# A change to a kernel

A Trainium2 kernel in Tile for eight cores. Each change is traced through the code before it is run; then its result is given, and at the end why.

## The inputs

From the reference program:

~~~python
kernel_name = 'mk_adj_resnorm_d2_adj_r2_251bb5'
~~~

The reference program's inputs, by name, type and shape, before any split over the cores:

~~~text
x: bfloat16 [64, 128, 256]
adj: bfloat16 [64, 128, 128]
L0_gnn_W: bfloat16 [256, 512]
L1_gnn_W1: bfloat16 [512, 256]
L1_gnn_b1: bfloat16 [512]
L1_gnn_gamma: bfloat16 [512]
L1_gnn_beta: bfloat16 [512]
L1_gnn_W2: bfloat16 [256, 512]
L1_gnn_b2: bfloat16 [256]
~~~

## The kernel

This version passes the check below.

~~~python
import concourse.bass as bass
import concourse.tile as tile
from concourse import mybir
from concourse.libnrt import (
    PhysicalAddress,
    get_dma_mask_from_physical,
    logical_to_physical_core_id,
)
BF = mybir.dt.bfloat16
F32 = mybir.dt.float32
ALU = mybir.AluOpType
ACTF = mybir.ActivationFunctionType
AX = mybir.AxisListType
PE, ACT, DVE, POOL = "pe", "act", "dve", "pool"
NG = 8
P = 128
ROUNDS = [(g,) for g in range(8)]
GROUPS = [(0, 1), (2, 3), (4, 5), (6, 7)]
R = len(ROUNDS)
SHIFT = 1.0 / 32
LOADS = [
    ('a', 0), ('x', 0, 1), ('w',), ('wcol',), ('w1',), ('a', 1), ('b1',), ('cols',), ('w2',), ('x', 1,
    3), ('a', 2), ('x', 3, 5), ('a', 3), ('x', 5, 8), ('b2',)]
ON_ACT = (1, 3, 5)
SCHEDULE = """
deg:0:D: h:0:D: dgx:0:D: dgr:0:D: an:0:D: wt:1:P:0 atr:0:P:1 w1m::A: wte:1:D: wt:0:P:2 ate:0:A: b1s::D: deg:1:D:
htt:0:P:3 wte:0:A: A:0,0:P:4 w1n::D: h:1:D: dgx:1:D: w1s::G: coe::D: dgr:1:D: hte:0:A: cb::D: w2t::P:5 Ae:0,0:A:
an:1:G: dd:0:P:6 w1t::P:7 A:1,0:P:0 dm:0:D: w2e::A: B:0,0:P:1 w1e::A: dmr:0:D: deg:2:D: Ae:1,0:A: BW::G: dr:0:D:
atr:1:P:2 h:2:D: dgx:2:D: w2m::P:3 hd:0:A: htb:0:G: rr:0,0:D: B:1,0:P:4 dgr:2:D: w2c::D: ate:1:A: an:2:G:
hdt:0:P:5 bn:0,0:D: A:2,0:P:7 w2q::A: hde:0:A: rr:1,0:D: BX::G: A:3,0:P:6 Ae:2,0:A: pp:0:P:0 ba:0,0:D: hte:1:D:
atr:2:P:1 bn:1,0:D: sq:0:A: dd:1:P:2 B:2,0:P:3 ppe:0:A: ate:2:D: rs:0:D: Ae:3,0:A: ba:1,0:D: dm:1:D: x1:0:D:
A:4,0:P:5 sq:1:A: A:5,0:P:4 rr:2,0:D: Ae:4,0:A: C:0:P:7 B:3,0:P:1 rs:1:D: dmr:1:D: bn:2,0:D: Ce:0:A: B:4,0:P:0
dr:1:D: Ae:5,0:A: x1:1:D: hd:1:G: rr:3,0:D: D:0,0:P:6 C:1:P:3 htb:1:G: ba:2,0:D: deg:3:D: D:0,1:P:5 De:0,0:A:
hdt:1:P:7 bn:3,0:D: sq:2:A: B:5,0:P:2 hs:0,0:G: Ce:1:A: dgx:3:D: rs:2:D: hde:1:D: De:0,1:A: V:0,0,0:P:4 hte:2:D:
hs:0,1:A: ba:3,0:D: pp:1:P:1 mn:2:D: rr:4,0:D: V:0,0,1:P: x1:2:A: D:1,0:P:6 dgr:3:D: b2x::D: S:0,0:P: an:3:G:
bn:4,0:D: ppe:1:A: D:1,1:P:3 De:1,0:A: dd:2:P:7 ms:0,0:D: C:2:P:5 ba:4,0:D: rr:5,0:D: De:1,1:A: xp:1:G:
atr:3:P:0 V:1,0,0:P:1 sq:3:A: dm:2:D: nv:0,0:D: Ce:2:A: dmr:2:D: V:1,0,1:P: rs:3:D: hs:1,1:G: ate:3:D: hs:1,0:A:
F0:1:P:6 dr:2:D: D:2,0:P:3 mn:3:D: h:3:D: sq2:0:A: htb:2:D: A:6,0:P:2 hd:2:G: x1:3:A: D:2,1:P:5 rs2:0:D:
bn:5,0:D: De:2,0:A: A:7,0:P:0 xp:2:G: Ve:0,0:D: sq:4:A: hdt:2:P:7 C:3:P:3 De:2,1:A: xp:0:D: S:1,0:P: V:2,0,0:P:4
Ae:6,0:A: hde:2:D: hs:2,0:G: ms:1,0:D: F0:0:P:5 hte:3:D: F:0:P: pp:2:P:7 Ce:3:A: rs:4:D: V:2,0,1:P: nv:1,0:D:
hs:2,1:G: fs:0,0:D: Ae:7,0:A: B:6,0:P:2 mn:4:D: ba:5,0:D: fa:0,0:D: xp:3:G: ppe:2:A: D:3,0:P:3 sq2:1:A:
rr:6,0:D: S:2,0:P: x1:4:A: D:3,1:P:0 rs2:1:D: ms:2,0:D: dd:3:P:7 Ve:1,0:D: B:7,0:P:2 De:3,0:A: xp:4:G: sq:5:A:
nv:2,0:D: dm:3:D: fq:0:A: F:1:P: bn:6,0:D: hs:3,0:A: C:4:P:3 V:3,0,0:P:1 fs:1,0:D: De:3,1:A: fr:0:D: Ce:4:A:
rs:5:D: ba:6,0:D: hs:3,1:G: V:3,0,1:P: fn:0:D: mn:5:D: sq2:2:A: dmr:3:D: F0:3:P:0 fa:1,0:D: x1:5:A: rr:7,0:D:
D:4,1:P:3 dr:3:D: S:3,0:P: rs2:2:D: fo:0,0:A: bn:7,0:D: D:4,0:P:2 hd:3:G: C:5:P:7 Ve:2,0:D: fq:1:A: F0:2:P:5
De:4,0:A: X:0:G: ms:3,0:D: fr:1:D: F:2:P: ba:7,0:D: De:4,1:A: nv:3,0:D: hdt:3:P:4 htb:3:G: hs:4,0:D: V:4,0,0:P:2
Ce:5:A: fo:1,0:D: V:4,0,1:P: hde:3:A: hs:4,1:G: D:5,0:P:3 sq:6:A: fs:2,0:D: pp:3:P:7 sq2:3:A: D:5,1:P:4 rs:6:D:
De:5,0:A: X:1:G: fa:2,0:D: rs2:3:D: F0:4:P:6 x1:6:D: ppe:3:A: S:4,0:P: V:5,0,0:P:3 hs:5,0:G: fq:2:A: ms:4,0:D:
sq:7:A: Ve:3,0:D: C:6:P:7 De:5,1:A: xp:6:G: fr:2:D: Ce:6:A: rs:7:D: nv:4,0:D: F:3:P: fn:2:D: V:5,0,1:P:
hs:5,1:A: x1:7:D: xp:5:G: D:6,0:P:1 sq2:4:A: fs:3,0:D: S:5,0:P: fo:2,0:A: D:6,1:P:4 rs2:4:D: xp:7:G: ms:5,0:D:
C:7:P:7 De:6,0:A: fa:3,0:D: Ve:4,0:D: F0:5:P:5 fq:3:A: V:6,0,0:P:1 nv:5,0:D: De:6,1:A: X:2:G: hs:6,0:D: F0:6:P:2
Ce:7:A: fr:3:D: F:4:P: hs:6,1:D: V:6,0,1:P: sq2:5:A: fn:3:D: fs:4,0:D: D:7,0:P:4 fo:3,0:A: rs2:5:D: D:7,1:P:7
fa:4,0:D: Ve:5,0:D: De:7,0:A: S:6,0:P: X:3:G: fq:4:A: ms:6,0:D: V:7,0,0:P:0 De:7,1:A: hs:7,0:G: nv:6,0:D: F:5:P:
fr:4:D: F0:7:P:4 sq2:6:A: fn:4:D: V:7,0,1:P: fs:5,0:D: hs:7,1:A: fo:4,0:A: rs2:6:D: S:7,0:P: fa:5,0:D: Ve:6,0:D:
fq:5:A: ms:7,0:D: X:4:G: F:6:P: fr:5:D: nv:7,0:D: fn:5:D: fs:6,0:D: sq2:7:A: fo:5,0:A: rs2:7:D: fa:6,0:D:
Ve:7,0:D: fq:6:A: X:5:G: fr:6:D: F:7:P: fn:6:D: fs:7,0:D: fo:6,0:A: fa:7,0:D: X:6:G: fq:7:A: fr:7:D: fo:7,0:D:
X:7:G:
"""
def plan():
    eng = {"P": PE, "A": ACT, "D": DVE, "G": POOL}
    done = []
    for word in SCHEDULE.split():
        f = word.split(":")
        done.append((f[0], tuple(int(k) for k in f[1].split(",") if k), eng[f[2]], [int(k) for k in f[3].split(",") if k]))
    return done
def input_shard_spec():
    ax = ("core_a", "core_b", "hbm")
    return {"x": (ax, None, None), "adj": (ax, None, None), "L1_gnn_W1": (ax, None), "L1_gnn_b1": (ax,),
            "L1_gnn_W2": (ax, None)}
def route(arm):
    rank = arm.logical % 8
    zero = logical_to_physical_core_id(arm.logical - rank, arm.node_id_4, trn_type="TRN2")
    pa = PhysicalAddress.from_phys(zero)
    mask = 0
    if rank:
        mask = get_dma_mask_from_physical(arm.pa.phys, zero)
    return rank, pa, mask
def kernel(tc, ins, outs):
    nc = tc.nc
    x, adj = ins["x"], ins["adj"]
    W, W1, W2 = ins["L0_gnn_W"], ins["L1_gnn_W1"], ins["L1_gnn_W2"]
    b1, gam, bet, b2 = ins["L1_gnn_b1"], ins["L1_gnn_gamma"], ins["L1_gnn_beta"], ins["L1_gnn_b2"]
    out = outs[0]
    V, S, T, G = nc.vector, nc.scalar, nc.tensor, nc.gpsimd
    with (
        tc.sbuf_pool(name="const", bufs=1) as cp,
        tc.psum_pool(name="p1", bufs=1) as p1,
    ):
        a_sb = cp.tile([P, NG, P], BF, name="a_sb")
        x_sb = cp.tile([P, NG, 256], BF, name="x_sb")
        w_sb = cp.tile([P, 2, 512], BF, name="w_sb")
        w1_sb = cp.tile([64, 256], BF, name="w1_sb")
        w2_sb = cp.tile([32, 512], BF, name="w2_sb")
        wcol = cp.tile([P, NG], BF, name="wcol")
        colh = cp.tile([P, 2, 4], BF, name="colh")
        b1r = cp.tile([64, 1], BF, name="b1r")
        b2r = cp.tile([P, 256], BF, name="b2r")
        b2h = cp.tile([P, 256], BF, name="b2h")
        ones = cp.tile([P, 256], BF, name="ones")
        V.memset(ones[:], 1.0)
        ar = adj[:, :, :].rearrange("g i j -> i g j")
        xr = x[:, :, :].rearrange("g n f -> n g f")
        for k, what in enumerate(LOADS):
            e = nc.scalar if k in ON_ACT else nc.sync
            if what[0] == "a":
                g = GROUPS[what[1]]
                e.dma_start(out=a_sb[:, g[0]:g[-1] + 1], in_=ar[:, g[0]:g[-1] + 1])
            elif what[0] == "x":
                e.dma_start(out=x_sb[:, what[1]:what[2]], in_=xr[:, what[1]:what[2]])
            elif what[0] == "w":
                e.dma_start(out=w_sb[:], in_=W[:, :].rearrange("(k p) f -> p k f", p=P))
            elif what[0] == "w1":
                e.dma_start(out=w1_sb[:], in_=W1[:, :])
            elif what[0] == "w2":
                e.dma_start(out=w2_sb[:], in_=W2[:, :])
            elif what[0] == "b1":
                e.dma_start(out=b1r[:], in_=b1[:].unsqueeze(1))
            elif what[0] == "b2":
                e.dma_start(out=b2r[:], in_=b2[:].partition_broadcast(P))
            elif what[0] == "wcol":
                e.dma_start(out=wcol[:], in_=adj[:, 0, :].rearrange("g j -> j g"))
            else:
                for n_, v_ in enumerate((gam, bet)):
                    e.dma_start(out=colh[:, n_], in_=v_[:].rearrange("(j p) -> p j", p=P))
        act0 = cp.tile([P, 1], F32, name="act0")
        S.activation(act0[:], ones[:, 0:1], ACTF.Sqrt)
        eps = cp.tile([P, 1], F32, name="eps")
        V.memset(eps[:], 1e-5)
        shift = cp.tile([P, 1], F32, name="shift")
        V.memset(shift[:], SHIFT)
        ident = cp.tile([P, P], BF, name="ident")
        G.memset(ident[:], 0.0)
        G.affine_select(out=ident[:], in_=ident[:], compare_op=ALU.not_equal, fill=1.0,
                        base=0, pattern=[[-1, P]], channel_multiplier=1)
        rhs = cp.tile([P, NG, 2, P], BF, name="rhs")
        V.tensor_copy(rhs[:, :, 0], ident[:].unsqueeze(1).broadcast_to([P, NG, P]))
        hhb = [cp.tile([P, 4, len(gs), P], BF, name=f"hh{i}") for i, gs in enumerate(ROUNDS)]
        hsq = [cp.tile([P, 4, len(gs), P], BF, name=f"hsq{i}") for i, gs in enumerate(ROUNDS)]
        ident2 = cp.tile([P, P], BF, name="ident2")
        G.tensor_scalar(ident2[:], ident[:], 2.0, None, ALU.mult)
        order = plan()
        B_ = {}
        banks = []
        def ps(key, shape, dt=F32):
            B_[key] = t_ = p1.tile(shape, dt, tag=f"k{banks.pop(0)}", name="ps_" + str(key[0]))
            return t_
        def sb(name, shape, dt=BF):
            B_[name] = t_ = cp.tile(shape, dt, name="_".join(str(k) for k in name))
            return t_
        def bc(ap, k):
            return ap.unsqueeze(2).broadcast_to([P, ap.shape[1], k])
        def copy(e, o, i):
            if e == ACT:
                S.copy(o, i)
            elif e == DVE:
                V.tensor_copy(o, i)
            else:
                G.tensor_copy(o, i)
        def scaled(e, o, i, s, n):
            if e == POOL:
                G.tensor_tensor(o, i, bc(s, P), ALU.mult)
            elif e == ACT:
                for g in range(n):
                    S.mul(o[:, g], i[:, g], s[:, g:g + 1])
            else:
                for g in range(n):
                    V.tensor_scalar_mul(o[:, g], i[:, g], s[:, g:g + 1])
        h = cp.tile([P, NG, P], BF, name="h")
        hT = cp.tile([P, NG, P], BF, name="hTm")
        hTB = cp.tile([P, NG, P], BF, name="hTB")
        hTD = cp.tile([P, NG, P], BF, name="hTD")
        pT = cp.tile([P, NG, P], BF, name="pT")
        def sl(q):
            return slice(GROUPS[q][0], GROUPS[q][-1] + 1)
        def ln(q):
            return len(GROUPS[q])
        def f_deg(e, q):
            V.tensor_reduce(sb(("deg", q), [P, ln(q)], F32)[:], a_sb[:, sl(q)], axis=AX.X, op=ALU.add)
        def f_h(e, q):
            V.tensor_scalar(h[:, sl(q)], a_sb[:, sl(q)], 0.0, None, ALU.not_equal)
        def f_dgx(e, q):
            d = B_["deg", q]
            V.tensor_scalar_max(d[:], d[:], 1e-6)
        def f_dgr(e, q):
            d = B_["deg", q]
            V.reciprocal(d[:], d[:])
        def f_an(e, q):
            scaled(e, sb(("an", q), [P, ln(q), P])[:], a_sb[:, sl(q)], B_["deg", q][:], ln(q))
        def f_atr(e, q):
            tp = ps(("at", q), [P, ln(q), P], BF)
            for g in range(ln(q)):
                T.transpose(tp[:, g], B_["an", q][:, g], ident[:])
        def f_ate(e, q):
            copy(e, rhs[:, sl(q), 1], B_["at", q][:])
        def f_htt(e, q):
            tp = ps(("ht", q), [P, ln(q), P], BF)
            for i, g in enumerate(GROUPS[q]):
                T.transpose(tp[:, i], h[:, g], ident[:])
        def f_hte(e, q):
            if ("ht", q) in B_:
                copy(e, hT[:, sl(q)], B_["ht", q][:])
            else:
                V.tensor_scalar(hT[:, sl(q)], rhs[:, sl(q), 1], 0.0, None, ALU.not_equal)
        def f_dd(e, q):
            sp = ps(("sp", q), [P, 2, 8])
            for i, g in enumerate(GROUPS[q]):
                T.matmul(sp[:, 0, i:i + 1], h[:, g], ones[:, 0:1], start=True, stop=True)
                T.matmul(sp[:, 1, i:i + 1], hT[:, g], wcol[:, g:g + 1], start=True, stop=True)
        def f_dm(e, q):
            V.tensor_scalar_max(sb(("dm", q), [P, 2, ln(q)], F32)[:], B_["sp", q][:, :, 0:ln(q)], 1e-30)
        def f_dmr(e, q):
            d = B_["dm", q]
            V.reciprocal(d[:], d[:])
        def f_dr(e, q):
            V.scalar_tensor_tensor(sb(("dr", q), [P, 2, ln(q)], F32)[:], B_["sp", q][:, :, 0:ln(q)], 0.0,
                                   B_["dm", q][:], ALU.is_gt, ALU.mult)
        def f_htb(e, q):
            scaled(e, hTB[:, sl(q)], hT[:, sl(q)], B_["dr", q][:, 0], ln(q))
        def f_hd(e, q):
            scaled(e, sb(("hds", q), [P, ln(q), P])[:], h[:, sl(q)], B_["dr", q][:, 1], ln(q))
        def f_hdt(e, q):
            tp = ps(("hd", q), [P, ln(q), P], BF)
            for g in range(ln(q)):
                T.transpose(tp[:, g], B_["hds", q][:, g], ident[:])
        def f_hde(e, q):
            copy(e, hTD[:, sl(q)], B_["hd", q][:])
        def f_pp(e, q):
            tp = ps(("pp", q), [P, ln(q), P])
            for i, g in enumerate(GROUPS[q]):
                T.matmul(tp[:, i], hTB[:, g], hTD[:, g], start=True, stop=True)
        def f_ppe(e, q):
            copy(e, pT[:, sl(q)], B_["pp", q][:])
        wT = cp.tile([P, 4, 256], BF, name="wT")
        pay1 = cp.tile([P, 64, 2], BF, name="pay1")
        wall1 = cp.tile([P, 8, 128], BF, name="wall1")
        w1T = wall1[:].rearrange("p r (o k) -> p (r o) k", k=2)
        pay = cp.tile([P, 164], BF, name="pay")
        wall = cp.tile([P, 8, 164], BF, name="wall")
        w2p = pay[:, 0:132].rearrange("p (j o) -> p j o", o=33)
        V.memset(w2p[:, :, 32:33], 1.0 / 512)
        c512 = cp.tile([P, 1], BF, name="c512")
        V.memset(c512[:], 1.0 / 512)
        w2r = cp.tile([P, 4, 32], BF, name="w2r")
        cols = cp.tile([P, 8], F32, name="cols")
        colb = cp.tile([P, 8], BF, name="colb")
        w1s = cp.tile([64, 256], BF, name="w1s")
        w1m = cp.tile([64, 1], F32, name="w1m")
        b1c = cp.tile([64, 1], F32, name="b1c")
        def f_wt(e, half):
            tp = ps(("wt", half), [P, 2, 2, P], BF)
            for k in range(2):
                for o in range(2):
                    kk = 2 * half + k
                    T.transpose(tp[:, k, o], w_sb[:, o, kk * P:(kk + 1) * P], ident[:])
        def f_wte(e, half):
            copy(e, wT[:, 2 * half:2 * half + 2], B_["wt", half][:])
        def f_w1m(e):
            S.activation(w1s[:], w1_sb[:], ACTF.Identity, accum_out=w1m[:])
        def f_b1s(e):
            V.tensor_scalar(b1c[:], b1r[:], 1.0 / 256 / SHIFT, None, ALU.mult)
        def f_w1n(e):
            V.scalar_tensor_tensor(w1m[:], w1m[:], -1.0 / 256, b1c[:], ALU.mult, ALU.add)
        def f_b2x(e):
            V.tensor_scalar(b2h[:], b2r[:], 0.5, None, ALU.mult)
        def f_w1s(e):
            if e == ACT:
                S.activation(w1s[:], w1_sb[:], ACTF.Identity, bias=w1m[:])
            elif e == POOL:
                G.tensor_tensor(w1s[:], w1_sb[:], w1m[:].broadcast_to([64, 256]), ALU.add)
            else:
                V.tensor_scalar(w1s[:], w1_sb[:], w1m[:], None, ALU.add)
        def f_w1t(e):
            tp = ps(("w1t",), [P, 2, 64], BF)
            for k in range(2):
                T.transpose(tp[:, k], w1s[:, k * P:(k + 1) * P], ident[0:64, 0:64])
        def f_w1e(e):
            copy(e, pay1[:].rearrange("p o k -> p k o"), B_["w1t",][:])
        def f_coe(e):
            copy(e, cols[:], colh[:].rearrange("p k j -> p (k j)"))
        def f_cb(e):
            V.tensor_scalar(colb[:, 0:4], cols[:, 0:4], 1.0 / 512, None, ALU.mult)
            V.tensor_copy(colb[:, 4:8], cols[:, 4:8])
        def f_w2t(e):
            tp = ps(("w2t",), [P, 4, 32], BF)
            for j in range(4):
                T.transpose(tp[:, j], w2_sb[:, j * P:(j + 1) * P], ident[0:32, 0:32])
        def f_w2e(e):
            copy(e, w2r[:], B_["w2t",][:])
        def f_w2m(e):
            mps = ps(("w2m",), [P, 2, 32])
            for k in range(2):
                for j in range(4):
                    T.matmul(mps[:, k], colb[:, 4 * k + j:4 * k + j + 1].broadcast_to([P, P]), w2r[:, j],
                             start=(j == 0), stop=(j == 3))
        def f_w2q(e):
            copy(e, pay[:, 132:164], B_["w2m",][:, 1])
        def f_w2c(e):
            for j in range(4):
                V.scalar_tensor_tensor(w2p[:, j, 0:32], w2r[:, j], cols[:, j:j + 1], B_["w2m",][:, 0],
                                       ALU.mult, ALU.subtract)
        mine = cp.tile([P, NG, 256], BF, name="mine")
        recv = cp.tile([P, 7, NG, 256], BF, name="recv")
        N_ = [len(gs) for gs in ROUNDS]
        def rt(name, r, shape, dt=BF):
            return B_[name, r] if (name, r) in B_ else sb((name, r), shape, dt)
        def f_A(e, r, i):
            c_ = ps(("c", r, i), [P, 2, 256])
            g = ROUNDS[r][i]
            for k in range(2):
                T.matmul(c_[:, k], x_sb[:, g, k * P:(k + 1) * P], rhs[:, g], start=True, stop=True)
        def f_Ae(e, r, i):
            copy(e, sb(("cat", r, i), [P, 2, 2, P])[:], B_["c", r, i][:])
        def f_B(e, r, i):
            o_ = ps(("b", r, i), [P, 256])
            for c in range(4):
                T.matmul(o_[:], B_["cat", r, i][:, c % 2, c // 2], wT[:, c], start=(c == 0), stop=(c == 3))
        def f_rr(e, r, i):
            V.scalar_tensor_tensor(sb(("rr", r, i), [P, 256])[:], B_["b", r, i][:], 0.0, x_sb[:, ROUNDS[r][i]],
                                   ALU.max, ALU.add)
        def f_bn(e, r, i):
            V.bn_stats(sb(("s6", r, i), [P, 6], F32)[:], B_["rr", r, i][:])
        def f_ba(e, r, i):
            V.bn_aggr(rt("mv1", r, [P, N_[r], 2], F32)[:, i], B_["s6", r, i][:])
        def f_sq(e, r):
            S.activation(sb(("rs", r), [P, N_[r]], F32)[:], B_["mv1", r][:, :, 1], ACTF.Sqrt, bias=eps[:])
        def f_rs(e, r):
            V.reciprocal(B_["rs", r][:], B_["rs", r][:])
        def f_mn(e, r):
            V.scalar_tensor_tensor(sb(("nm1", r), [P, 1], F32)[:], B_["mv1", r][:, :, 0], -1.0, B_["rs", r][:],
                                   ALU.mult, ALU.mult)
        def f_x1(e, r):
            o = sb(("x1", r), [P, 256])[:]
            if e == ACT:
                S.activation(o, B_["rr", r, 0][:], ACTF.Identity, bias=B_["nm1", r][:], scale=B_["rs", r][:])
            else:
                V.tensor_scalar(o, B_["rr", r, 0][:], B_["mv1", r][:, 0, 0:1], B_["rs", r][:], ALU.subtract, ALU.mult)
        def f_xp(e, r):
            (G if e == POOL else V).tensor_tensor(sb(("xp", r), [P, 256])[:], B_["x1", r][:], b2h[:], ALU.add)
        def f_C(e, r):
            u_ = ps(("u", r), [P, 2, N_[r], P])
            for i in range(N_[r]):
                for k in range(2):
                    T.matmul(u_[:, k, i], B_["x1", r][:, k * P:(k + 1) * P], pT[:, ROUNDS[r][i]],
                             start=True, stop=True)
        def f_Ce(e, r):
            o = sb(("uT", r), [P, 2, N_[r], P])[:]
            if e == ACT:
                S.activation(o, B_["u", r][:], ACTF.Identity, bias=shift[:])
            else:
                V.tensor_scalar(o, B_["u", r][:], SHIFT, None, ALU.add)
        def f_D(e, r, j2):
            h_ = ps(("h", r, j2), [P, 2, N_[r], P])
            for jj in range(2):
                j = j2 * 2 + jj
                for k in range(2):
                    T.matmul(h_[:, jj], w1T[:, j * P:(j + 1) * P, k], B_["uT", r][:, k],
                             start=(k == 0), stop=(k == 1))
        def f_De(e, r, j2):
            o, i = hhb[r][:, 2 * j2:2 * j2 + 2], B_["h", r, j2][:]
            if e == ACT:
                S.activation(o, i, ACTF.Relu)
            else:
                V.tensor_scalar_max(o, i, 0.0)
        def f_hs(e, r, j2):
            o, i = hsq[r][:, 2 * j2:2 * j2 + 2], hhb[r][:, 2 * j2:2 * j2 + 2]
            if e == ACT:
                S.activation(o, i, ACTF.Square)
            else:
                (G if e == POOL else V).tensor_tensor(o, i, i, ALU.mult)
        def f_V(e, r, i, j2):
            v_ = B_["v", r, i] if j2 else ps(("v", r, i), [P, 266])
            o = v_[:, 0:264].rearrange("p (s o) -> p s o", o=33)
            for j in (2 * j2, 2 * j2 + 1):
                T.matmul(o, hhb[r][:, j, i], wall[:, :, 33 * j:33 * j + 33], start=(j == 0), stop=False)
        def f_S(e, r, i):
            for j in range(4):
                T.matmul(B_["v", r, i][:, 264:265], hsq[r][:, j, i], c512[:], start=False, stop=(j == 3))
        def f_ms(e, r, i):
            m = B_["v", r, i][:, 32:33]
            V.tensor_scalar(rt("ms", r, [P, N_[r]], F32)[:, i:i + 1], m, m, None, ALU.mult)
        def f_nv(e, r, i):
            V.tensor_scalar(rt("nv", r, [P, N_[r]], F32)[:, i:i + 1], B_["v", r, i][:, 264:265],
                            B_["ms", r][:, i:i + 1], 0.0, ALU.subtract, ALU.max)
        def f_sq2(e, r):
            S.activation(sb(("rs2", r), [P, N_[r]], F32)[:], B_["nv", r][:], ACTF.Sqrt, bias=eps[:])
        def f_rs2(e, r):
            V.reciprocal(B_["rs2", r][:], B_["rs2", r][:])
        def f_Ve(e, r, i):
            V.scalar_tensor_tensor(sb(("vs", r), [P, 8, 32])[:],
                                   B_["v", r, i][:, 0:264].rearrange("p (s o) -> p s o", o=33)[:, :, 0:32],
                                   B_["rs2", r][:, i:i + 1], wall[:, :, 132:164], ALU.mult, ALU.add)
        def f_F0(e, r):
            y_ = ps(("y", r), [P, N_[r], 256])
            T.matmul(y_[:, 0], ident2[:], B_["xp", r][:], start=True, stop=False)
        def f_F(e, r):
            T.matmul(B_["y", r][:, 0], pT[:, ROUNDS[r][0]], B_["vs", r][:].rearrange("p s o -> p (s o)"), start=False, stop=True)
        def f_fs(e, r, i):
            V.bn_stats(sb(("s6f", r, i), [P, 6], F32)[:], B_["y", r][:, i])
        def f_fa(e, r, i):
            V.bn_aggr(rt("mv2", r, [P, N_[r], 2], F32)[:, i], B_["s6f", r, i][:])
        def f_fq(e, r):
            S.activation(sb(("rf", r), [P, N_[r]], F32)[:], B_["mv2", r][:, :, 1], ACTF.Sqrt, bias=eps[:])
        def f_fr(e, r):
            V.reciprocal(B_["rf", r][:], B_["rf", r][:])
        def f_fn(e, r):
            V.scalar_tensor_tensor(sb(("nm", r), [P, N_[r]], F32)[:], B_["mv2", r][:, :, 0], -1.0, B_["rf", r][:],
                                   ALU.mult, ALU.mult)
        def f_fo(e, r, i):
            o = mine[:, ROUNDS[r][i]]
            if e == ACT:
                S.activation(o, B_["y", r][:, i], ACTF.Identity, bias=B_["nm", r][:, i:i + 1],
                             scale=B_["rf", r][:, i:i + 1])
            else:
                V.tensor_scalar(o, B_["y", r][:, i], B_["mv2", r][:, i, 0:1], B_["rf", r][:, i:i + 1],
                                ALU.subtract, ALU.mult)
        stages = {k[2:]: f for k, f in locals().items() if k.startswith("f_")}
        orr = out[:, :, :].rearrange("(s g) n f -> n s g f", s=8)
        ET = mybir.EngineType
        MS = {ET.PE, ET.Activation, ET.DVE, ET.Pool}
        with tc.collective(replica_groups=[list(range(8))], shared_outs=[recv[:], wall1[:], wall[:]], sems=R + 2) as cc:
            def exchange(rs):
                for arm in tc.SwitchCoreId([ET.Pool, ET.SP], n=256):
                    rank, pa, mask = route(arm)
                    if rank:
                        for r in rs:
                            gs = ROUNDS[r]
                            s_ = slice(gs[0], gs[-1] + 1)
                            cc.remote_dma(recv[:, rank - 1, s_], mine[:, s_], remote_sem=cc.sems[r],
                                          pid=pa.pnc, routing_id=pa.rid, dma_engine_mask=mask)
                    else:
                        n = 0
                        for k in range(1, 8):
                            src = logical_to_physical_core_id(arm.logical + k, arm.node_id_4, trn_type="TRN2")
                            n += bin(get_dma_mask_from_physical(src, arm.pa.phys)).count("1")
                        for r in rs:
                            gs = ROUNDS[r]
                            s_ = slice(gs[0], gs[-1] + 1)
                            nc.sync.dma_start(out=orr[:, 0, s_], in_=mine[:, s_])
                            cc.wait_inc(cc.sems[r], n, acquire=[recv[:, :, s_]])
                            for g in gs:
                                nc.sync.dma_start(out=orr[:, 1:8, g], in_=recv[:, :, g])
            with tc.manual_schedule(engines=MS):
                warm = p1.tile([P, 256], F32, tag="k7", name="ps_w")
                for _ in range(14):
                    T.matmul(warm[:], ones[:, 0:P], ones[:], start=True, stop=True)
                for name, args, eng, take in order:
                    if name in ("BW", "BX"):
                        k = R + (name == "BX")
                        to, src = (wall, pay[:]) if name == "BX" else (wall1, pay1[:].rearrange("p o k -> p (o k)"))
                        inc = cc.remote_dma_broadcast_einops(to[:], src, remote_sem=cc.sems[k], repeat="R p f -> S p R f")
                        cc.wait_inc(cc.sems[k], inc, acquire=[to[:]])
                        continue
                    if name == "X":
                        exchange([args[0]])
                        continue
                    banks[:] = take
                    stages[name](eng, *args)
~~~

## The check

Each version is built for the chip and then run in the instruction-level simulator with its race detector on. The run must end, and the outputs must be finite and agree with the reference within bounds. A version can fail by a data race, a semaphore race, a deadlock, NaN or inf, wrong values, a read of memory that it has not written, or a refusal by the build. The simulator fills memory that was never written with NaN and refuses most reads of bytes that still belong to an earlier tile. Tile gives a tile its slot at its first write; tiles of one tag take their slots in the order in which the code first writes them, while other ready work may be reordered; a deadlock over slots is found when the kernel is built.

## Change 1, to the kernel above

~~~diff
--- before.py
+++ after.py
@@ -322,9 +322,9 @@
         def f_ba(e, r, i):
             V.bn_aggr(rt("mv1", r, [P, N_[r], 2], F32)[:, i], B_["s6", r, i][:])
         def f_sq(e, r):
-            S.activation(sb(("rs", r), [P, N_[r]], F32)[:], B_["mv1", r][:, :, 1], ACTF.Sqrt, bias=eps[:])
+            G.tensor_scalar(sb(("rs", r), [P, N_[r]], F32)[:], B_["mv1", r][:, :, 1], 1e-5, -0.5, ALU.add, ALU.pow)
         def f_rs(e, r):
-            V.reciprocal(B_["rs", r][:], B_["rs", r][:])
+            pass
         def f_mn(e, r):
             V.scalar_tensor_tensor(sb(("nm1", r), [P, 1], F32)[:], B_["mv1", r][:, :, 0], -1.0, B_["rs", r][:],
                                    ALU.mult, ALU.mult)
~~~

### Trace

1. The diff has two hunks inside one block. `f_sq` changes from a ScalarE `S.activation(..., ACTF.Sqrt, bias=eps[:])` into `G.tensor_scalar(..., 1e-5, -0.5, ALU.add, ALU.pow)`, writing the tile `("rs", r)` of shape [P, 1] F32 and reading `B_["mv1", r][:, :, 1]`, an SBUF tile. `f_rs` changes from a VectorE reciprocal in place to `pass`. No PSUM bank, semaphore, pool tag or shape is altered.

2. Arithmetic of the new value. Before: sqrt(var + 1e-5), then 1/that. After: (var + 1e-5) ** -0.5. The two agree mathematically. Operand order: `tensor_scalar(out, in, s1, s2, op0, op1)`, as in `V.tensor_scalar(b1c[:], b1r[:], 1.0 / 256 / SHIFT, None, ALU.mult)` and `f_nv`, where `ALU.subtract, ALU.max` follow two scalars. So op0 = add with 1e-5, op1 = pow with -0.5. With var = 1.0 this gives about 0.999995; with var = 0 it gives 316.2, finite. bn_aggr's variance is non-negative up to rounding, and rr is relu plus x with 256 spread values, so the base stays positive.

3. Where do the operands lie? `mv1` comes from `rt("mv1", r, [P, N_[r], 2], F32)`, through `sb`, which calls `cp.tile`; `cp` is an SBUF pool. GpSimd cannot access PSUM, by the Trainium skill's PSUM page; neither operand is there. The input slice is [P, 1] with a step of two floats, the output [P, 1]; both shapes match and both are fp32.

4. Is `tensor_scalar` legal on GpSimd with pow? `G.tensor_scalar(ident2[:], ident[:], 2.0, None, ALU.mult)` shows the instruction on that engine with one op. Two ops with immediates is the same instruction form. For pow on this engine the Trainium skill does not say; no printed line shows a refusal. The accuracy of a software pow is likewise unstated, though the result is rounded into a bf16 x1 downstream, so an error of many ulp would not show.

5. Placement under `manual_schedule`. The word `sq:0:A:` gives eng = ACT, passed as `e`; `f_sq(e, r)` ignores `e` and issues on G. The loop calls `stages[name](eng, *args)`, and nothing printed compares `eng` to the issuing queue. `MS = {ET.PE, ET.Activation, ET.DVE, ET.Pool}` includes Pool, so Pool's instructions are in that set. The order on Pool is the code order.

6. Does every reader come after the writer in code order? Round 0: `ba:0,0:D:`, then `sq:0:A:`, `rs:0:D:`, `x1:0:D:`. Round 3: `ba:3,0` , `sq:3:A:`, `rs:3:D:`, `mn:3:D:`, `x1:3:A:`. Round 7: `sq:7:A:`, `rs:7:D:`, `x1:7:D:`. `f_x1` on DVE reads `B_["rs", r][:]`, and `f_mn` reads it for 2, 3, 4, 5. `sb(("rs", r), ...)` names the tile inside `f_sq`, so the key exists before each reader.

7. Synchronisation: DVE's `x1:0` formerly read DVE's own reciprocal; now it reads a Pool result, a cross-engine edge. Tile's dependency tracking derives this RAW from the tile access and emits the wait. ACT's `x1:3` waits on Pool too. Input: DVE `bn_aggr` to Pool RAW, tracked likewise. Nothing hand-synchronised touches these tiles.

8. Could Pool close a cycle? Pool's work before `sq:0` includes `w1s::G`, `an:1`, `BW::G`, `an:2`, `htb:0` and `BX::G`. Code order is a valid sequential order for every local engine, so edges point backwards. The collective is the remaining case: does `BW` or `BX` stall Pool on a peer needing a later instruction? Each core's BW send depends on `w1e`, and BX on `w2q` and `w2c`, all earlier than `sq:0` in the schedule. Peers therefore send without needing `sq`. The exchanges `X:0` to `X:7` come after `F:0`, and `sq:7:A:` precedes `X:2` but follows `X:1`. X:1's rank-0 arm waits on `sems[1]`, met by peers' `fo:1`; those do not depend on `sq:7`. Pool sends in that arm depend on `mine[:, 1]` only. No cycle results.

9. Reuse hazards: the pool has bufs=1 and every tile a distinct name, so `rs` is not recycled. The removed ACT Sqrt leaves `sq2` and `fq` using Sqrt, with `eps` still written. PSUM banks are untouched.

10. Weighing: the riskiest access is the new Pool `pow` on `("rs", r)`, closed as to memory by `cp.tile` in `sb` and as to order by Tile's tracked dependency. Builder acceptance of pow on Pool is the remaining doubt. The forecast is a pass.

Verdict before the run: it passes the check (chance of passing: 80 in 100).

### Result

The version was refused by the build.

~~~text
AssertionError: tensor_scalar on nc.gpsimd: op0=add and op1=pow must each be one of bypass, add, subtract, mult, max, min, is_equal, is_gt, is_ge, is_le, is_lt, the Pool engine's TENSOR_SCALAR op set (neuron-cc: NCC_IXCG966 "Instruction engine check failed (Pool)"; a bit-vector op pair is a Vector-engine-only form there, NCC_IBIR766). not_equal and the bit-vector ops run on nc.vector.tensor_scalar; divide, pow, mod and abs_max on neither engine's tensor_scalar
~~~

## Why change 1 failed

Another version passed the same check. Against the failing version:

~~~diff
--- before.py
+++ after.py
@@ -126,6 +126,8 @@
         S.activation(act0[:], ones[:, 0:1], ACTF.Sqrt)
         eps = cp.tile([P, 1], F32, name="eps")
         V.memset(eps[:], 1e-5)
+        mhalf = cp.tile([P, 1], F32, name="mhalf")
+        V.memset(mhalf[:], -0.5)
         shift = cp.tile([P, 1], F32, name="shift")
         V.memset(shift[:], SHIFT)
         ident = cp.tile([P, P], BF, name="ident")
@@ -322,7 +324,7 @@
         def f_ba(e, r, i):
             V.bn_aggr(rt("mv1", r, [P, N_[r], 2], F32)[:, i], B_["s6", r, i][:])
         def f_sq(e, r):
-            G.tensor_scalar(sb(("rs", r), [P, N_[r]], F32)[:], B_["mv1", r][:, :, 1], 1e-5, -0.5, ALU.add, ALU.pow)
+            t_ = sb(("rs", r), [P, N_[r]], F32)[:]; G.tensor_scalar(t_, B_["mv1", r][:, :, 1], 1e-5, None, ALU.add); G.tensor_tensor(t_, t_, mhalf[:], ALU.pow)
         def f_rs(e, r):
             pass
         def f_mn(e, r):
~~~

The build stops at the first traced call of the new `f_sq`: `G.tensor_scalar(sb(("rs", r), [P, N_[r]], F32)[:], B_["mv1", r][:, :, 1], 1e-5, -0.5, ALU.add, ALU.pow)`. The message names the pair `op0=add and op1=pow` and requires that each lie in the Pool engine's TENSOR_SCALAR set: bypass, add, subtract, mult, max, min and five comparisons, `not_equal` not among them. `add` is in it; `pow` is not. Shapes, memory and ordering play no part. The deciding rule comes from the message; no skill page lists the op set.

The repair replaces that line in `f_sq` by two instructions. `G.tensor_scalar(t_, B_["mv1", r][:, :, 1], 1e-5, None, ALU.add)` uses only a permitted op, and `G.tensor_tensor(t_, t_, mhalf[:], ALU.pow)` takes the exponent as a tensor, filled by `V.memset(mhalf[:], -0.5)`. The refusal covers the `tensor_scalar` form, and the passing version shows that the builder accepts `pow` in `tensor_tensor` on Pool. The same function, (var + 1e-5) to the power -0.5, is still computed, so this is a cure, with an instruction that exists, and not a silenced check.

On a chip. The build refuses this version, so no program exists and nothing reaches a chip.

The trace in hindsight. Step 4 went wrong. It held that "Two ops with immediates is the same instruction form" and that "no printed line shows a refusal", so legality was taken from `G.tensor_scalar(ident2[:], ident[:], 2.0, None, ALU.mult)`, a line that proves only `mult`. Legality goes by op, instruction and engine together: Pool refuses `pow` in `tensor_scalar` and accepts it in `tensor_tensor`. The printed kernel gave a hint but no proof: every inverse square root is built from `ACTF.Sqrt` and `V.reciprocal`, and no `pow` appears anywhere. Step 10 named acceptance of `pow` as the remaining doubt, yet ranked it below a pass.

Step 8 rests on a false picture: it treats the rank-0 arm's `cc.wait_inc(cc.sems[r], n, acquire=...)` as something that could hold Pool. By default that call executes nothing; later accesses to the acquired `recv` slice wait. The step also places Pool's sends in that arm, but the rank-0 arm sends nothing: `cc.remote_dma` stands under `if rank:`, in the other arms. The conclusion of no cycle is unaffected. Step 2's 316.2 for zero variance, and steps 3, 6 and 7 on memory and ordering, stand.

To carry over. When a change puts a new ALU op into a `tensor_scalar`, check each of op0 and op1 against that engine's own op set: Pool's takes `add` and `mult` but not `pow`, and by the message the Vector engine's `tensor_scalar` does not take `pow` either. An earlier call of the same instruction with another op proves nothing about the new op.
